# A change to a kernel

A Trainium2 kernel in raw Bass. Each change is traced through the code before it is run; then its result is given, and at the end why.

## The inputs

From the reference program:

~~~python
kernel_name = 'mk_seq_preln_d2_jaxref_r8_03c967'
~~~

The reference program's inputs, by name, type and shape:

~~~text
L0_attn_x: float32 [8, 512, 256]
L0_attn_W_dt: float32 [256, 256]
L0_attn_b_dt: float32 [256]
L0_attn_W_B: float32 [256, 256]
L0_attn_W_C: float32 [256, 256]
L0_attn_A_log: float32 [256]
L0_attn_D_skip: float32 [256]
L0_ffn_router_weight: float32 [64, 256]
L0_ffn_gate_up_proj: float32 [64, 256, 192]
L0_ffn_down_proj: float32 [64, 96, 256]
L1_attn_Wq: float32 [256, 2048]
L1_attn_bq: float32 [2048]
L1_attn_Wkd: float32 [256, 64]
L1_attn_bkd: float32 [64]
L1_attn_Wku: float32 [64, 1024]
L1_attn_bku: float32 [1024]
L1_attn_Wo: float32 [2048, 256]
L1_attn_bo: float32 [256]
L1_ffn_gate_W_packed: int32 [2048, 128]
L1_ffn_gate_scales: float32 [2048, 8]
L1_ffn_up_W_packed: int32 [2048, 128]
L1_ffn_up_scales: float32 [2048, 8]
L1_ffn_down_W_packed: int32 [256, 1024]
L1_ffn_down_scales: float32 [256, 64]
~~~

## The kernel

This version passes the check below. Parts that the changes do not touch are left out, as marked.

~~~python
from contextlib import ExitStack
import numpy as np
import concourse.bass as bass
from concourse import mybir
F32 = mybir.dt.float32
BF16 = mybir.dt.bfloat16
F16 = mybir.dt.float16
I32 = mybir.dt.int32
ALU = mybir.AluOpType
ACT = mybir.ActivationFunctionType
AX = mybir.AxisListType
ds = bass.ds
P = 128
NB, S, D = 8, 512, 256
T = NB * S
TT = S // P
DC = D // P
# ... lines 18 to 23 left out
NH, HD, NKV, LAT, SELD, SELK = 16, 128, 4, 64, 64, 64
# ... lines 25 to 43 left out
def stage1(nc, a, acc, xg, slots):
    xa = acc[0]
    with ExitStack() as st:
        sp = Space(nc, st, "s1_")
        sb, sem = sp.sb, sp.sem
        ident = sb("ident", [P, P])
# ... lines 50 to 103 left out
        before = sb("before", [P, NE], BF16)
# ... lines 105 to 153 left out
        o_done = sem("o_done")
# ... lines 155 to 208 left out
        def _(sy):
# ... lines 210 to 218 left out
            with sy.Fori(0, NB // 2) as i:
                for u in range(2):
                    sy.wait_ge(x_free, seq(i, u) + 1)
                    sy.dma_start(xb[:, u], one(x_v[ds(seq(i, u), 1)])).then_inc(x_in[u], 16)
            sy.wait_ge(blank_out, 16 * (NCH - 1))
        @block.gpsimd
        def _(po):
            po.sem_inc(x_free, 2)
            po.memset(blank[:], 0.0).then_inc(blank_done, 1)
            po.memset(ident[:], 0.0).then_inc(consts_pool, 1)
# ... lines 229 to 246 left out
            def front(n, u, m):
                po.wait_ge(veps_done, n)
                po.tensor_tensor(rstd[:], veps[:], half_neg[:], ALU.pow).then_inc(rstd_done, 1)
                po.wait_ge(xn_done, n)
                po.wait_ge(x_in[u], m * 16)
                po.tensor_tensor(xd[:, u], xn[:, u], dskip[:].unsqueeze(1).broadcast_to([P, TT, D]),
                                 ALU.mult).then_inc(dx_done, 1)
                po.wait_ge(dx_done, n)
                po.tensor_tensor(xd[:, u], xd[:, u], xb[:, u], ALU.add).then_inc(xd_done, 1)
                po.wait_ge(xd_done, n)
                po.sem_inc(x_free, 1)
                if not first(n):
                    po.wait_ge(h_done, (n - 1) * DC)
                for c in range(DC):
                    po.wait_ge(ub_done, (n - 1) * DC + c + 1)
                    po.tensor_tensor(ux[:, c], ub[:, c], xnt[:, c], ALU.mult).then_inc(ux_done, 1)
# ... lines 263 to 275 left out
        def _(ac):
# ... lines 277 to 281 left out
            def front(n, u, m):
                k = (n - 1) * DC
                if not first(n):
                    ac.wait_ge(ux_done, k)
                    ac.wait_ge(h_done, k)
                for c in range(DC):
                    ac.wait_ge(t_done, k + c + 1)
                    ac.copy(xnt[:, c], bank_t[c][:]).then_inc(xnt_done, 1)
                for c in range(DC):
                    ac.wait_ge(d_done, k + c + 1)
                    ac.activation(z[:, c], bank_d[c][:], ACT.Identity, bias=b_dt[:, c:c + 1]).then_inc(z_done, 1)
                for c in range(DC):
                    ac.wait_ge(z_done, k + c + 1)
                    ac.activation(az[:, c], z[:, c], ACT.Abs).then_inc(az_done, 1)
                for c in range(DC):
                    ac.wait_ge(az_done, k + c + 1)
                    ac.activation(ez[:, c], az[:, c], ACT.Exp, scale=-1.0).then_inc(ez_done, 1)
                for c in range(DC):
                    ac.wait_ge(ez_done, k + c + 1)
                    ac.activation(lz[:, c], ez[:, c], ACT.Ln, bias=1.0).then_inc(lz_done, 1)
                for c in range(DC):
                    ac.wait_ge(dt_done, k + c + 1)
                    ac.activation(abar[:, c], dt[:, c], ACT.Exp, scale=a_neg[:, c:c + 1]).then_inc(abar_done, 1)
            def back(n, u):
                for c in range(DC):
                    ac.wait_ge(t2_done, (n - 1) * DC + c + 1)
                    ac.copy(xn2t[:, c], bank_t[c][:]).then_inc(xn2t_done, 1)
# ... lines 309 to 312 left out
                ac.dma_start(one(xg_v[ds(n - 1, 1)]), rows[:]).then_inc(rows_out, 16)
                ac.dma_start(one(xa_v[ds(n - 1, 1)]), x1[:]).then_inc(xa_out, 16)
# ... lines 315 to 325 left out
        def _(pe):
            pe.wait_ge(consts_in, 16 * 7)
            pe.wait_ge(consts_pool, 13)
            def front(n, u, m):
                k = (n - 1) * DC
                pe.wait_ge(xn_done, n)
                for c in range(DC):
                    for t in range(TT):
                        mm = pe.transpose(bank_t[c][:, t * P:(t + 1) * P], xn[:, u, t, c * P:(c + 1) * P], ident[:])
                    mm.then_inc(t_done, 1)
                pe.wait_ge(xnt_done, k + DC)
                if not first(n):
                    pe.wait_ge(z_done, k)
                    pe.wait_ge(ub_done, k)
                    pe.wait_ge(acc_free, n - 1)
                for w, banks, done in ((w_dt, bank_d, d_done), (w_b, bank_b, b_done)):
                    for m in range(DC):
                        for c in range(DC):
                            mm = pe.matmul(banks[m][:], w[:, c, m * P:(m + 1) * P], xnt[:, c],
                                           start=(c == 0), stop=(c == DC - 1))
                        mm.then_inc(done, 1)
            def back(n, u):
# ... lines 348 to 350 left out
                for half in range(2):
# ... lines 352 to 356 left out
                    mm.then_inc(o_done, 1)
# ... lines 358 to 381 left out
                for half in range(2):
                    for gg in range(EG // 2):
                        g = half * (EG // 2) + gg
                        for t in range(TT):
                            mm = pe.matmul(bank_b[half][:, gg * 128:(gg + 1) * 128],
# ... lines 387 to 390 left out
            front(1, 0, 1)
            with pe.Fori(0, NB // 2 - 1) as i:
                for u in range(2):
                    front(seq(i, u) + 2, 1 - u, i + 1 + u)
                    back(seq(i, u) + 1, u)
            front(NB, 1, NB // 2)
# ... lines 397 to 399 left out
            for lo in range(LO):
                mm = pe.matmul(bank_t[0][:, 0:2 * NE], spread[:, lo],
                               slot_m[:, :, :, lo, :].rearrange("p g v e -> p v e g"),
                               start=(lo == 0), stop=(lo == LO - 1))
            mm.then_inc(fin_pe, 1)
        @block.vector
        def _(ve):
# ... lines 407 to 416 left out
            ve.tensor_reduce(same_e[:], ident[:].rearrange("p (h j) -> p j h", j=LO), AX.X, ALU.add).then_inc(same_done, 1)
            def alone(ve):
                ve.nop(nofuse=True)
            def norm(src, st_, mv_, ve_, rs_, dst, n, sems):
                s_stat, s_mv, s_ve, s_rs, s_out = sems
                for t in range(TT):
                    ve.bn_stats(st_[:, t], src(t)).then_inc(s_stat, 1)
                for t in range(TT):
                    ve.wait_ge(s_stat, (n - 1) * TT + t + 1)
                    alone(ve)
                    ve.bn_aggr(mv_[:, t], st_[:, t]).then_inc(s_mv, 1)
                ve.wait_ge(s_mv, n * TT)
                ve.tensor_scalar(ve_[:], mv_[:, :, 1], EPS, None, ALU.add).then_inc(s_ve, 1)
# ... lines 430 to 433 left out
            def front(n, u, m):
                k = (n - 1) * DC
                ve.wait_ge(x_in[u], m * 16)
                norm(lambda t: xb[:, u, t], stat, mv, veps, rstd, lambda t: xn[:, u, t], n,
                     (stat_done, mv_done, veps_done, rstd_done, xn_done))
                for c in range(DC):
                    ve.wait_ge(lz_done, k + c + 1)
                    ve.scalar_tensor_tensor(out=dt[:, c], in0=z[:, c], scalar=0.0, in1=lz[:, c],
                                            op0=ALU.max, op1=ALU.add).then_inc(dt_done, 1)
                for c in range(DC):
                    ve.wait_ge(dt_done, k + c + 1)
                    ve.wait_ge(b_done, k + c + 1)
                    ve.tensor_tensor(ub[:, c], bank_b[c][:], dt[:, c], ALU.mult).then_inc(ub_done, 1)
                for c in range(DC):
                    ve.wait_ge(ux_done, k + c + 1)
                    ve.wait_ge(abar_done, k + c + 1)
                    ve.tensor_tensor_scan(h[:, u, c], abar[:, c], ux[:, c], 0.0, ALU.mult, ALU.add).then_inc(h_done, 1)
            def back(n, u):
# ... lines 452 to 454 left out
                for half in range(2):
                    ve.wait_ge(o_done, (n - 1) * 2 + half + 1)
                    ve.wait_ge(xd_done, n)
                    t0 = half * 2
                    ve.tensor_tensor(x1[:, t0:t0 + 2].rearrange("p t d -> p (t d)"), bank_o[half][:],
                                     xd[:, u, t0:t0 + 2].rearrange("p t d -> p (t d)"), ALU.add).then_inc(x1_done, 1)
# ... lines 461 to 466 left out
                alone(ve)
                for t in range(TT):
                    ve.max(top8[:, t], lg[:, t]).then_inc(top_done, 1)
                for t in range(TT):
                    ve.wait_ge(top_done, (n - 1) * TT + t + 1)
                    alone(ve)
# ... lines 473 to 480 left out
                ve.tensor_reduce(esum[:], es[:], AX.X, ALU.add).then_inc(esum_done, 1)
# ... lines 482 to 487 left out
                ve.scalar_tensor_tensor(out=q0[:].rearrange("p t e -> p (t e)"), in0=sel[:].rearrange("p t e -> p (t e)"),
                                        scalar=-1024.0, in1=bank_o[1][:, 0:TT * NE], op0=ALU.mult, op1=ALU.add)\
                    .then_inc(q0_done, 1)
                ve.tensor_reduce(bsum[:], sel[:].rearrange("p t e -> p e t"), AX.X, ALU.add).then_inc(bsum_done, 1)
                ve.wait_ge(q0_done, n)
                ve.sem_inc(q_free, 1)
                ve.tensor_scalar(qi[:], q0[:], 1023.0, None, ALU.add).then_inc(qi_done, 1)
                ve.wait_ge(bsum_done, n)
                ve.tensor_tensor(before_f[:], before_f[:], bsum[:], ALU.add).then_inc(beforef_done, 1)
# ... lines 497 to 505 left out
                for t in range(TT):
# ... lines 507 to 513 left out
                    ve.tensor_scalar(oh_v[:, t, 1], oh_lo[:], tile_no[:, ds(m, 1)], None, ALU.mult).then_inc(v_done, 1)
                    ve.wait_ge(v_done, 2 * m + 2)
                for half in range(2):
                    ve.wait_ge(inv_done, (n - 1) * 2 + half + 1)
                    part = slot_acc[:, half * (EG // 2):(half + 1) * (EG // 2)].rearrange("p g v l e -> p (g v l e)")
                    ve.tensor_tensor(part, bank_b[half][:], part, ALU.add).then_inc(acc_done, 1)
                ve.wait_ge(acc_done, 2 * n)
                ve.sem_inc(acc_free, 1)
            front(1, 0, 1)
            with ve.Fori(0, NB // 2 - 1) as i:
                for u in range(2):
                    front(seq(i, u) + 2, 1 - u, i + 1 + u)
                    back(seq(i, u) + 1, u)
            front(NB, 1, NB // 2)
# ... lines 528 to 535 left out
            for lo in range(LO):
                ins = ve.tensor_copy(spread[:, lo, :, lo], same_hi[:])
# ... lines 538 to 541 left out
            ve.scalar_tensor_tensor(out=tid[:], in0=tokf[:, 1], scalar=float(P), in1=tokf[:, 0],
                                    op0=ALU.mult, op1=ALU.add).then_inc(fin, 1)
            ve.tensor_scalar(emp[:], tokf[:, 0], 0.5, float(2 * T), ALU.is_lt, ALU.mult).then_inc(fin, 1)
            ve.wait_ge(fin, 5)
            ve.tensor_scalar(gf[:], tid[:], -1.0, 0.0, ALU.add, ALU.max).then_inc(fin, 1)
            ve.scalar_tensor_tensor(out=sf[:], in0=tid[:], scalar=-1.0, in1=emp[:], op0=ALU.add, op1=ALU.add)\
# ... lines 548 to 554 left out
def stage2(nc, a, acc, xg, slots, wffn):
    R = 4
    PIECE = 3 * FN // NE
    with ExitStack() as st:
        sp = Space(nc, st, "s2_")
        sb, sem = sp.sb, sp.sem
        ident = sb("ident2", [P, P])
# ... lines 562 to 608 left out
        def known(e):
            return isinstance(e, int)
# ... lines 611 to 624 left out
        def _(sy):
            def load(e, j):
                sy.dma_start(w_gu[:, j], gu_v[ds(e, 1)].rearrange("o p c f -> (o p) c f")).then_inc(w_in[j], 16)
                sy.dma_start(w_dn[0:FF, j], dn_v[ds(e, 1)].rearrange("o f d -> (o f) d")).then_inc(w_in[j], 16)
# ... lines 629 to 638 left out
        def _(po):
            po.memset(ident[:], 0.0).then_inc(id0, 1)
            po.wait_ge(id0, 1)
            po.affine_select(out=ident[:], in_=ident[:], compare_op=ALU.not_equal, fill=1.0, base=0,
# ... lines 643 to 648 left out
            def scatter(e, j, i):
# ... lines 650 to 654 left out
                po.indirect_dma_start(acc[c], bass.IndirectOffsetOnAxis(ap=sidx[:, j], axis=0), ys[:, j], None,
                                      bounds_check=T - 1, oob_is_err=False, compute_op=ALU.add)\
# ... lines 657 to 667 left out
        def _(ac):
            def turned(e, j):
                ac.wait_ge(t_done, e + 1)
                ac.copy(xet[:, j % 2].rearrange("p c s -> p (c s)"), bank_t[j % 2][:, 0:DC * P]).then_inc(xet_done, 1)
# ... lines 672 to 674 left out
            def weigh(e, j):
                ac.wait_ge(y_done, e + 1)
                ac.activation(ys[:, j], bank_y[j % 2][:, 0:D], ACT.Copy, scale=xe[:, j, ds(e + D, 1)])\
                    .then_inc(ys_done, 1)
            def step(e, j, i):
                if not known(e) or e + 2 < NE:
                    turned(e + 2, j + 2)
# ... lines 682 to 685 left out
            turned(0, 0)
            turned(1, 1)
# ... lines 688 to 690 left out
        def _(pe):
            pe.wait_ge(id_done, 1)
            def turn(e, j, i):
                pe.wait_ge(xe_in[j % R], i * 16 + 16)
                for c in range(DC):
                    mm = pe.transpose(bank_t[j % 2][:, c * P:(c + 1) * P], xe[:, j % R, c * P:(c + 1) * P], ident[:])
                mm.then_inc(t_done, 1)
# ... lines 698 to 710 left out
            def step(e, j, i):
                if not known(e) or e + 2 < NE:
                    turn(e + 2, j + 2, i + (j + 2) // R)
# ... lines 714 to 716 left out
            turn(0, 0, 0)
            turn(1, 1, 0)
# ... lines 719 to 721 left out
        def _(ve):
            def gather_index(e, j):
                ve.tensor_copy(gidx[:, j], slots[:, ds(e, 1), 0]).then_inc(gidx_done, 1)
            def scatter_index(e, j):
                ve.tensor_copy(sidx[:, j], slots[:, ds(e, 1), 1]).then_inc(sidx_done, 1)
# ... lines 727 to 730 left out
            def dequantise(e):
                w = codes[:, ds(e * PIECE, PIECE)]
# ... lines 733 to 737 left out
                ve.tensor_scalar(va[:], mag[:], 2.0, -8.0, ALU.mult, ALU.add).then_inc(va_done, 1)
                ve.tensor_scalar(vd[:], sgn[:], -0.25, 1.0, ALU.mult, ALU.add).then_inc(vd_done, 1)
                ve.wait_ge(va_done, e + 1)
                ve.scalar_tensor_tensor(out=vb[:], in0=mag[:], scalar=-2.0, in1=va[:], op0=ALU.add, op1=ALU.max)\
# ... lines 742 to 749 left out
                ve.tensor_tensor(wffn[:, :, ds(e * PIECE, PIECE)], va[:],
                                 scales[:, ds(e * PIECE, PIECE)].unsqueeze(1).broadcast_to([P, 2, PIECE]),
# ... lines 752 to 768 left out
def stage3(nc, a, acc, wffn, out):
    H2 = HD // 2
    QS = float(HD) ** -0.5
    AUG = LAT + 1
    WIDE = S + (TT - 1) * P
    with ExitStack() as st:
        sp = Space(nc, st, "s3_")
        sb, sem = sp.sb, sp.sem
        ident = sb("ident3", [P, P])
# ... lines 778 to 780 left out
        wq = sb("wq", [P, DC, NH * HD])
        wqs = sb("wqs", [P, 4, DC, HD])
        wst = sb("wst", [P, 4, 2, 2, P])
        wqsel = sb("wqsel", [P, DC, SELD])
        wkd = sb("wkd", [P, DC, LAT])
        wkk = sb("wkk", [P, NKV, HD])
        wksel = sb("wksel", [P, SELD])
        bq = sb("bq", [P, NH])
        bk = sb("bk", [P, NKV])
        bkd = sb("bkd", [P, 1])
        bqsel = sb("bqsel", [P, 1])
        bksel = sb("bksel", [P, 1])
        rcos = sb("rcos", [P, S])
        rsin = sb("rsin", [P, S])
        wvo = sb("wvo", [P, NH // 2, D])
        obias = sb("obias", [P, D])
        bv_sb = sb("bv_sb", [P, NKV])
# ... lines 798 to 800 left out
        bnbuf4 = sb("bnbuf4", [P, TT, 6])
        mv3 = sb("mv3", [P, TT, 2])
        mv4 = sb("mv4", [P, TT, 2])
# ... lines 804 to 809 left out
        xo = sb("xo", [P, TT, D])
        x4 = sb("x4", [P, TT, D])
        xn4 = sb("xn4", [P, TT, D])
        xn3t = sb("xn3t", [P, DC, S])
        xn4t = sb("xn4t", [P, 2, S])
        kvdt = sb("kvdt", [P, S])
        kva = sb("kva", [P, TT, AUG])
        qsel = sb("qsel", [P, S])
        ksel = sb("ksel", [P, S])
        qst = sb("qst", [P, P])
        kr = sb("kr", [P, NKV, S])
        qa = sb("qa", [P, S])
        qb = sb("qb", [P, S])
# ... lines 823 to 831 left out
        ym = sb("ym", [P, TT, NH, LAT])
        gl, it = pr[:, 0:2], pr[:, 2:4]
        yt = qr[:].rearrange("p j n -> p (j n)").rearrange("p (s c q) -> p s c q", s=2, c=NH // 2)
        sr = sm
        eq, eo = pt[:, 0], pt[:, 1]
        ka, kb = qa, qb
        xs, ob = xin[0], xn4
        bvb = xn4[:, 0:2].rearrange("p t d -> p (t d)").rearrange("p (g q) -> p g q", g=NKV)
        bo_sb = x4[:, 0]
        wvt_sb = x4[:, 1].rearrange("p (g l) -> p g l", g=NKV)
        wo_sb = ym[:].rearrange("p t h l -> p (t h l)").rearrange("p (h d) -> p h d", h=NH)
        bq_ = sp.banks("bank3_q", 2)
        bs = sp.banks("bank3_s", 2)
        bp = sp.banks("bank3_p", 2)
        by = sp.banks("bank3_y", 2)
        names = """w3_in c0 c3 wvt_done wvo_done ob_ready obias_done xs_done xt_done stat3 agg3 ve3 rs3 xn3_done xo_done
            t3_done xn3t_done kvd_done kvdt_done kvt_done kva_done qk_done qksel_done k_done krope_a krope_done kr_done
            q_done qrope_a qrope_done qr_done s_done ttr_done exp_done tp_done pte_done pv_done rec_done norm_done
            yt_done yte_done o_done x4_done stat4 agg4 ve4 rs4 xn4_done t4_done xn4t_done
# ... lines 851 to 853 left out
        (w3_in, c0, c3, wvt_done, wvo_done, ob_ready, obias_done, xs_done, xt_done, stat3, agg3, ve3, rs3, xn3_done, xo_done,
         t3_done, xn3t_done, kvd_done, kvdt_done, kvt_done, kva_done, qk_done, qksel_done, k_done, krope_a,
         krope_done, kr_done, q_done, qrope_a, qrope_done, qr_done, s_done, ttr_done, exp_done, tp_done, pte_done,
         pv_done, rec_done, norm_done, yt_done, yte_done, o_done, x4_done, stat4, agg4, ve4, rs4, xn4_done,
# ... lines 858 to 867 left out
        def quads(eng, step):
            with eng.Fori(0, 3) as g:
                for j in range(4):
                    step(g, j)
            for j in range(4):
# ... lines 873 to 878 stand in the diff
            return [(o, TT - 1 - o) for o in range(TT)]
        block = nc.Block()
        block.__enter__()
        @block.sync
        def _(sy):
            for dst, src in ((wq[:], a["wq"].rearrange("(c p) n -> p c n", p=P)),
                             (wqsel[:], a["wqsel"].rearrange("(c p) n -> p c n", p=P)),
                             (wkd[:], a["L1_attn_Wkd"].rearrange("(c p) n -> p c n", p=P)),
                             (wkk[0:LAT], a["wkk"].rearrange("l (g n) -> l g n", g=NKV)),
                             (wksel[0:LAT], a["wksel"]),
                             (bq[:], a["bq"]), (bk[:], a["bk"]), (bkd[0:LAT], a["bkd"]),
                             (bqsel[0:SELD], a["bqsel"]), (bksel[0:SELD], a["bksel"]),
# ... lines 891 to 895 left out
            def load_x(b):
                if not isinstance(b, int):
                    sy.wait_ge(xo_done, b)
                    sy.wait_ge(xn3_done, b)
                for c in range(NCH):
                    sy.dma_start(xin[c][:], one(acc_v[c][ds(b, 1)])).then_inc(x_in[c], 16)
            def stage_q(g, j):
                sy.dma_start(wqs[:, j], wq[:, :, ds((g * 4 + j) * HD, HD)]).then_inc(wq_in[j], 16)
            def stage_ffn(g, j):
                for w in range(2):
                    sy.dma_start(wst[:, j, w], wffn[:, :, ds(w * FN + (g * 4 + j) * P, P)]).then_inc(wst_in[j], 16)
# ... lines 907 to 912 left out
            def sequence(b, more):
                if more:
# ... lines 915 to 919 left out
                if more:
# ... lines 921 to 927 left out
                if more:
# ... lines 929 to 932 left out
                sy.dma_start(one(out_v[ds(b, 1)]), ob[:]).then_inc(out_done, 16)
# ... lines 934 to 938 left out
        def _(po):
            po.memset(ident[:], 0.0).then_inc(c0, 1)
# ... lines 941 to 947 left out
            po.affine_select(out=ident[:], in_=ident[:], compare_op=ALU.not_equal, fill=1.0, base=0,
# ... lines 949 to 952 left out
                             base=(TT - 1) * P, pattern=[[-1, WIDE]], channel_multiplier=1).then_inc(c3, 1)
            po.sem_inc(qr_done, 1)
            po.sem_inc(kr_done, 1)
# ... lines 956 to 969 stand in the diff
                po.tensor_tensor(qr[:, j], qa[:], qb[:], ALU.add).then_inc(qr_done, 1)
            def attention(b):
                with po.Fori(0, 4) as g:
                    for j in range(4):
                        rotate(b, g, j)
            def second_norm(b):
                po.wait_ge(ve4, b + 1)
# ... lines 977 to 988 stand in the diff
        def _(ac):
            ac.sem_inc(exp_done, 2)
            ac.sem_inc(pte_done, 2)
            ac.sem_inc(yte_done, 2)
            ac.sem_inc(gelu_done, 2)
            ac.wait_ge(w3_in, 16 * N_W)
            for hp in range(NH // 2):
                ac.wait_ge(wvt_done, hp + 1)
                ac.copy(wvo[0:LAT, hp], bs[hp % 2][0:LAT, 0:D])
                ac.copy(wvo[LAT:P, hp], bs[hp % 2][0:LAT, D:2 * D]).then_inc(wvo_done, 1)
            def front(b):
# ... lines 1000 to 1011 stand in the diff
                ac.wait_ge(ms_done, b * 4 + i + 1)
                ac.wait_ge(qksel_done, b * 2 + 2)
                ac.copy(qst[0:SELD], qsel[0:SELD, ds(i * P, P)]).then_inc(qst_done, 1)
            def exponents(b, g, j, o):
# ... lines 1016 to 1018 left out
                ac.activation(pr[:, t, 0:n], sm[:, o % 2, 0:n], ACT.Exp, bias=nm[:, o % 2], scale=-1.0)\
                    .then_inc(exp_done, 1)
            def head(b, g, j):
                k = (b * 16 + g * 4 + j) * 4
                for o, t in tiles():
                    n = (t + 1) * P
                    ac.wait_ge(tp_done, k + o + 1)
                    ac.wait_ge(pv_done, k + o + 1)
                    ac.copy(pt[:, o % 2, 0:n], bp[o % 2][:, 0:n]).then_inc(pte_done, 1)
                    if o > 0 and following(g, j):
# ... lines 1029 to 1041 stand in the diff
                    ac.copy(xn4t[:, c], bp[c][:]).then_inc(xn4t_done, 1)
            def gelu(b, g, j):
                f = b * 16 + g * 4 + j
                ac.wait_ge(g_done, f + 1)
# ... lines 1046 to 1063 stand in the diff
                        select_query(b + 1, g)
                    gelu(b, g, j)
                quads(ac, chunk)
            with ac.Fori(0, NB - 1) as b:
# ... lines 1068 to 1070 left out
        def _(pe):
            pe.sem_inc(pv_done, 2)
            pe.sem_inc(o_done, 2)
# ... lines 1074 to 1077 left out
            for hp in range(NH // 2):
                if hp >= 2:
                    pe.wait_ge(wvo_done, hp - 1)
                for i in range(2):
                    h = hp * 2 + i
                    mm = pe.matmul(bs[hp % 2][0:LAT, i * D:(i + 1) * D], wvt_sb[:, h // G], wo_sb[:, h],
                                   start=(i == 0), stop=True, skip_group_check=True)
                mm.then_inc(wvt_done, 1)
            pe.wait_ge(ob_ready, NKV)
            for h in range(NH):
                mm = pe.matmul(bp[0][:, 0:D], bvb[:, h // G], wo_sb[:, h], start=(h == 0), stop=(h == NH - 1))
            mm.then_inc(ob_ready, 1)
            def front(b):
                pe.wait_ge(xn3_done, b + 1)
                for c in range(DC):
# ... lines 1093 to 1118 stand in the diff
                alone(pe)
                pe.matmul(bs[0][:], qst[0:SELD], ksel[0:SELD], start=True, stop=True).then_inc(ms_done, 1)
            def query(b, g, j):
                m = b * 16 + g * 4 + j
# ... lines 1123 to 1129 stand in the diff
                m = b * 16 + g * 4 + j
                n = (t + 1) * P
                if o == 0:
                    pe.wait_ge(qr_done, m + 1 + 1)
                pe.wait_ge(ttr_done, m * 4 + o + 1)
                pe.matmul(bs[o % 2][:, 0:n], qr[:, j, t * P:(t + 1) * P],
                          kr[:, ds(g, 1), 0:n].rearrange("p o n -> p (o n)"), start=True, stop=True)\
                    .then_inc(s_done, 1)
            def head(b, g, j):
                m = b * 16 + g * 4 + j
                k = m * 4
                def transpose(o, t):
                    pe.wait_ge(exp_done, k + o + 1 + 2)
                    pe.wait_ge(pte_done, k + o + 1)
                    for i in range(t + 1):
                        mm = pe.transpose(bp[o % 2][:, i * P:(i + 1) * P], pr[:, t, i * P:(i + 1) * P], ident[:])
                    mm.then_inc(tp_done, 1)
# ... lines 1147 to 1154 left out
                if not (isinstance(g, int) and g == 3 and j >= 2):
                    query(b, g + (j + 2) // 4, (j + 2) % 4)
                for o, t in tiles():
                    transpose(o, t)
                    if following(g, j):
                        scores(b, *following(g, j), o)
# ... lines 1161 to 1188 stand in the diff
                    for t in range(TT):
                        mm = pe.transpose(bp[c][:, t * P:(t + 1) * P], xn4[:, t, c::2], ident[:])
                    mm.then_inc(t4_done, 1)
                pe.wait_ge(xn4t_done, b * 2 + 2)
                for c in range(2):
                    pe.matmul(bp[c][:], zero_w[:], zero_m[:], start=True, stop=False, skip_group_check=True)
            def gate_up(b, g, j):
# ... lines 1196 to 1199 left out
                for w, banks, done in ((0, bq_, g_done), (1, by, u_done)):
# ... lines 1201 to 1203 left out
            def down(b, g, j):
                f = b * 16 + g * 4 + j
                pe.wait_ge(inter_done, f + 1 + 2)
                at = 2 * FN + (g * 2 + j // 2) * D
                for t in range(TT):
                    mm = pe.matmul(bp[t // 2][:, (t % 2) * D:(t % 2 + 1) * D], it[:, j % 2, t * P:(t + 1) * P],
                                   wffn[:, j % 2, ds(at, D)], start=False, stop=False, skip_group_check=True)
# ... lines 1211 to 1236 stand in the diff
                    pe.wait_ge(qksel_done, b * 2 + 4)
                    pe.wait_ge(kva_done, b + 2)
                gate_up(b, 0, 0)
                def chunk(g, j):
                    if j == 0 and more:
# ... lines 1242 to 1247 stand in the diff
                sequence(b, True)
            sequence(NB - 1, False)
        @block.vector
        def _(ve):
            ve.sem_inc(xs_done, 1)
            ve.sem_inc(x4_done, 2)
            ve.sem_inc(krope_done, 2)
            ve.sem_inc(qrope_done, 2)
# ... lines 1256 to 1263 left out
            for g in range(NKV):
                ve.tensor_copy(bvb[:, g], bv_sb[:, g:g + 1].broadcast_to([P, P])).then_inc(ob_ready, 1)
            ve.wait_ge(ob_ready, NKV + 1)
            ve.tensor_tensor(obias[:], bp[0][:, 0:D], bo_sb, ALU.add)\
                .then_inc(obias_done, 1)
            def sum_stats(b, t):
# ... lines 1270 to 1272 left out
                ins = ve.tensor_tensor(xs[:, t], xin[0][:, t], xin[1][:, t], ALU.add)
# ... lines 1274 to 1277 left out
                ve.bn_stats(bnbuf[:, t], xs[:, t]).then_inc(stat3, 1)
                ve.wait_ge(stat3, b * 4 + t + 1)
                alone(ve)
                ve.bn_aggr(mv3[:, t], bnbuf[:, t]).then_inc(agg3, 1)
            def first_norm(b):
                ve.wait_ge(agg3, b * 4 + 4)
                ve.tensor_scalar(veps3[:], mv3[:, :, 1], EPS, None, ALU.add).then_inc(ve3, 1)
# ... lines 1285 to 1288 left out
            def rotary(src, bias, ta, tb, done_a, done, n):
                ve.scalar_tensor_tensor(out=ta[:], in0=src[:], scalar=bias(0, P), in1=rcos[:], op0=ALU.add, op1=ALU.mult)\
                    .then_inc(done_a, 1)
                ve.scalar_tensor_tensor(out=tb[H2:P], in0=src[0:H2], scalar=bias(0, H2), in1=rsin[0:H2], op0=ALU.add,
# ... lines 1293 to 1300 stand in the diff
                    rotary(bq_[g % 2], lambda lo, hi: bk[lo:hi, g:g + 1], ka, kb, krope_a, krope_done, n)
            def query(b, g, j):
# ... lines 1303 to 1309 stand in the diff
                n = (t + 1) * P
                ve.wait_ge(s_done, k + o + 1)
                ve.wait_ge(exp_done, k + o + 1)
                alone(ve)
                ve.tensor_tensor_reduce(sm[:, o % 2, 0:n], bs[o % 2][:, 0:n], mask[:, t, 0:n], -QS, 3.0e38,
                                        ALU.add, ALU.min, nm[:, o % 2]).then_inc(ttr_done, 1)
            def head(b, g, j):
                m = b * 16 + g * 4 + j
                k = m * 4
                if not (isinstance(g, int) and g == 3 and j >= 2):
                    query(b, g + (j + 2) // 4, (j + 2) % 4)
# ... lines 1321 to 1323 left out
                ve.wait_ge(pv_done, k + 4 + 2)
                y = by[j % 2][:, 0:TT * AUG].rearrange("p (t l) -> p t l", l=AUG)
                ve.wait_ge(norm_done, m + 2)
                ve.reciprocal(rec[:], y[:, :, LAT]).then_inc(rec_done, 1)
# ... lines 1328 to 1345 stand in the diff
                ve.wait_ge(out_done, b * 16 + 16)
                for t in range(TT):
                    ins = ve.tensor_scalar(xn4[:, t], x4[:, t], mv4[:, t, 0:1], rstd4[:, t:t + 1], ALU.subtract, ALU.mult)
                ins.then_inc(xn4_done, 1)
            def select_start(b, i):
                ve.wait_ge(ms_done, b * 4 + i + 1 + 1)
                ve.tensor_tensor(s0[:], bs[0][:], causal[:, ds((TT - 1) * P - i * P, S)], ALU.add).then_inc(s0_done, 1)
            def select_round(b, i, r):
# ... lines 1354 to 1359 left out
                alone(ve)
                ve.max(m8[:], src).then_inc(mx_done, 1)
                ve.wait_ge(mx_done, n + 1)
                alone(ve)
                ve.match_replace(sr[:, r % 2], m8[:], src, GONE).then_inc(mr_done, 1)
            def select_end(b, i):
# ... lines 1366 to 1369 left out
                ve.tensor_tensor(eo, eq, offdiag[:, ds((TT - 1) * P - i * P, S)], ALU.mult).then_inc(eo_done, 1)
                ve.wait_ge(eo_done, n)
                ve.tensor_tensor(mask[:, ds(i, 1)].rearrange("p o n -> p (o n)"), eo,
                                 causal[:, ds((TT - 1) * P - i * P, S)], ALU.add).then_inc(mask_done, 1)
            def hidden(b, g, j):
                f = b * 16 + g * 4 + j
                ve.wait_ge(u_done, f + 1)
                ve.wait_ge(gelu_done, f + 1 + 2)
                ve.wait_ge(dn_done, f + 1)
                ve.tensor_tensor(it[:, j % 2], by[j % 2][:], gl[:, j % 2], ALU.mult).then_inc(inter_done, 1)
# ... lines 1380 to 1395 stand in the diff
                    head(b, g, j)
                    if more and isinstance(g, int):
                        sum_stats(b + 1, j)
# ... lines 1399 to 1411 stand in the diff
                        if j == 3:
                            select_end(b + 1, g)
                quads(ve, chunk)
                ve.wait_ge(dn_done, b * 16 + 16 + 2)
                ve.wait_ge(out_done, b * 16 + 16)
                for half in range(2):
                    t0 = half * 2
                    ve.tensor_tensor(ob[:, t0:t0 + 2].rearrange("p t d -> p (t d)"), bp[half][:],
                                     x4[:, t0:t0 + 2].rearrange("p t d -> p (t d)"), ALU.add).then_inc(fo_done, 1)
# ... lines 1421 to 1425 left out
def lay_out(inputs):
# ... lines 1427 to 1442 left out
    kd = NKV * HD
    a["wq"] = t["L1_attn_Wq"].reshape(D, NH, HD)[:, :, pair].reshape(D, NH * HD)
    a["wqsel"] = t["L1_attn_Wq"][:, :SELD]
    a["wkk"] = wku[:, :kd].reshape(LAT, NKV, HD)[:, :, pair].reshape(LAT, kd)
    a["wksel"] = wku[:, :SELD]
    a["wvt"] = wku[:, kd:].reshape(LAT, NKV, HD).transpose(2, 1, 0)
    a["bq"] = t["L1_attn_bq"].reshape(NH, HD)[:, pair].T
    a["bk"] = bku[:kd].reshape(NKV, HD)[:, pair].T
    a["bv"] = bku[kd:].reshape(NKV, HD).T
    a["bkd"] = t["L1_attn_bkd"][:, None]
    a["bqsel"] = t["L1_attn_bq"][:SELD, None]
    a["bksel"] = bku[:SELD, None]
# ... lines 1455 to 1485 left out
~~~

## The check

Each version is built for the chip and then run in the instruction-level simulator with its race detector on. The run must end, and the outputs must be finite and agree with the reference within bounds. A version can fail by a data race, a semaphore race, a deadlock, NaN or inf, wrong values, a read of memory that it has not written, or a refusal by the build. The simulator fills memory that was never written with NaN and refuses most reads of bytes that still belong to an earlier tile.

## Change 1, to the kernel above

~~~diff
--- before.py
+++ after.py
@@ -873,6 +873,10 @@
                 step(3, j)
         def alone(eng):
             eng.nop(nofuse=True)
+        def query_bank(g, j):
+            return bs[1] if isinstance(g, int) and g == 0 and j < 2 else bq_[j % 2]
+        def early(g, j):
+            return j // 2 if isinstance(g, int) and g == 3 and j % 2 == 0 else None
         def following(g, j):
             return None if isinstance(g, int) and g == 3 and j == 3 else (g + (j + 1) // 4, (j + 1) % 4)
         def tiles():
@@ -956,14 +960,14 @@
             def first_norm(b):
                 po.wait_ge(ve3, b + 1)
                 po.tensor_tensor(rstd3[:], veps3[:], half_neg[:], ALU.pow).then_inc(rs3, 1)
-            def front(b):
+            def keys(b, g):
+                po.wait_ge(krope_done, b * 4 + g + 1 + 2)
+                po.tensor_tensor(kr[:, g], ka[:], kb[:], ALU.add).then_inc(kr_done, 1)
+            def residual(b):
                 po.wait_ge(x4_done, b * 4 + 2)
                 po.wait_ge(xs_done, b + 2)
                 po.tensor_tensor(xo[:], xs[:], obias[:].unsqueeze(1).broadcast_to([P, TT, D]), ALU.add)\
                     .then_inc(xo_done, 1)
-                for g in range(NKV):
-                    po.wait_ge(krope_done, b * 4 + g + 1 + 2)
-                    po.tensor_tensor(kr[:, g], ka[:], kb[:], ALU.add).then_inc(kr_done, 1)
             def rotate(b, g, j):
                 c = g * 4 + j
                 po.wait_ge(qrope_done, b * 16 + c + 1 + 2)
@@ -977,12 +981,18 @@
                 po.tensor_tensor(rstd4[:], veps4[:], half_neg[:], ALU.pow).then_inc(rs4, 1)
             po.wait_ge(obias_done, 1)
             first_norm(0)
-            front(0)
+            for g in range(NKV):
+                keys(0, g)
+            residual(0)
             with po.Fori(0, NB - 1) as b:
                 attention(b)
                 first_norm(b + 1)
+                keys(b + 1, 0)
+                keys(b + 1, 1)
                 second_norm(b)
-                front(b + 1)
+                keys(b + 1, 2)
+                keys(b + 1, 3)
+                residual(b + 1)
             attention(NB - 1)
             second_norm(NB - 1)
         @block.scalar
@@ -1000,12 +1010,13 @@
                 for c in range(DC):
                     ac.wait_ge(t3_done, b * 2 + c + 1)
                     ac.copy(xn3t[:, c], bq_[c][:]).then_inc(xn3t_done, 1)
-            def front2(b):
+            def latents(b):
                 ac.wait_ge(kvd_done, b + 1)
                 ac.activation(kvdt[0:LAT], by[0][0:LAT, :], ACT.Identity, bias=bkd[0:LAT]).then_inc(kvdt_done, 1)
+            def selectors(b):
                 ac.wait_ge(qk_done, b + 1)
-                ac.activation(qsel[0:SELD], bs[0][0:SELD, :], ACT.Identity, bias=bqsel[0:SELD]).then_inc(qksel_done, 1)
-                ac.activation(ksel[0:SELD], bs[1][0:SELD, :], ACT.Identity, bias=bksel[0:SELD]).then_inc(qksel_done, 1)
+                ac.activation(qsel[0:SELD], bq_[0][0:SELD, :], ACT.Identity, bias=bqsel[0:SELD]).then_inc(qksel_done, 1)
+                ac.activation(ksel[0:SELD], bq_[1][0:SELD, :], ACT.Identity, bias=bksel[0:SELD]).then_inc(qksel_done, 1)
                 ac.wait_ge(kvt_done, b + 1)
                 ac.copy(kva[:, :, 0:LAT], by[1][:, 0:TT * LAT].rearrange("p (t l) -> p t l", l=LAT)).then_inc(kva_done, 1)
             def select_query(b, i):
@@ -1029,13 +1040,12 @@
                         exponents(b, *following(g, j), o - 1)
                 if following(g, j):
                     exponents(b, *following(g, j), TT - 1)
-            def turned(b):
-                for t in range(TT):
-                    for half in range(2):
-                        ac.wait_ge(yt_done, b * 8 + t * 2 + half + 1)
-                        ac.wait_ge(o_done, b * 4 + t + 1)
-                        ac.copy(yt[:, t % 2, half * 4:half * 4 + 4].rearrange("p c q -> p (c q)"), bp[half][:])\
-                            .then_inc(yte_done, 1)
+            def turned(b, t):
+                for half in range(2):
+                    ac.wait_ge(yt_done, b * 8 + t * 2 + half + 1)
+                    ac.wait_ge(o_done, b * 4 + t + 1)
+                    ac.copy(yt[:, t % 2, half * 4:half * 4 + 4].rearrange("p c q -> p (c q)"), bp[half][:])\
+                        .then_inc(yte_done, 1)
             def turned4(b):
                 for c in range(2):
                     ac.wait_ge(t4_done, b * 2 + c + 1)
@@ -1046,18 +1056,24 @@
                 ac.wait_ge(inter_done, f + 1)
                 ac.activation(gl[:, j % 2], bq_[j % 2][:], ACT.Gelu_apprx_tanh).then_inc(gelu_done, 1)
             front(0)
-            front2(0)
+            latents(0)
+            selectors(0)
             with ac.Fori(0, TT) as i:
                 select_query(0, i)
             def sequence(b, more):
                 for o in range(TT):
                     exponents(b, 0, 0, o)
                 quads(ac, lambda g, j: head(b, g, j))
+                turned(b, 0)
+                turned(b, 1)
                 if more:
                     front(b + 1)
-                turned(b)
+                turned(b, 2)
                 if more:
-                    front2(b + 1)
+                    latents(b + 1)
+                turned(b, 3)
+                if more:
+                    selectors(b + 1)
                 turned4(b)
                 def chunk(g, j):
                     if j == 0 and more:
@@ -1093,26 +1109,26 @@
                     for t in range(TT):
                         mm = pe.transpose(bq_[c][:, t * P:(t + 1) * P], xn3[:, t, c * P:(c + 1) * P], ident[:])
                     mm.then_inc(t3_done, 1)
-            def front2(b):
+            def latents(b):
                 pe.wait_ge(xn3t_done, b * 2 + 2)
                 alone(pe)
                 for c in range(DC):
                     mm = pe.matmul(by[0][0:LAT, :], wkd[:, c], xn3t[:, c], start=(c == 0), stop=(c == DC - 1))
                 mm.then_inc(kvd_done, 1)
-                pe.wait_ge(x4_done, b * 4 + 2)
-                alone(pe)
-                for c in range(DC):
-                    pe.matmul(bs[0][0:SELD, :], wqsel[:, c], xn3t[:, c], start=(c == 0), stop=(c == DC - 1))
+            def selectors(b):
+                for c in range(DC):
+                    pe.matmul(bq_[0][0:SELD, :], wqsel[:, c], xn3t[:, c], start=(c == 0), stop=(c == DC - 1))
                 pe.wait_ge(kvdt_done, b + 1)
                 alone(pe)
-                pe.matmul(bs[1][0:SELD, :], wksel[0:LAT], kvdt[0:LAT], start=True, stop=True).then_inc(qk_done, 1)
+                pe.matmul(bq_[1][0:SELD, :], wksel[0:LAT], kvdt[0:LAT], start=True, stop=True).then_inc(qk_done, 1)
                 for t in range(TT):
                     mm = pe.transpose(by[1][:, t * LAT:(t + 1) * LAT], kvdt[0:LAT, t * P:(t + 1) * P], ident[0:LAT, 0:LAT])
                 mm.then_inc(kvt_done, 1)
-                for g in range(NKV):
-                    pe.wait_ge(krope_done, b * 4 + g + 1)
-                    alone(pe)
-                    pe.matmul(bq_[g % 2][:], wkk[0:LAT, g], kvdt[0:LAT], start=True, stop=True).then_inc(k_done, 1)
+            def keys(b, g):
+                pe.wait_ge(qksel_done, b * 2 + 2)
+                pe.wait_ge(krope_done, b * 4 + g + 1)
+                alone(pe)
+                pe.matmul(bq_[g % 2][:], wkk[0:LAT, g], kvdt[0:LAT], start=True, stop=True).then_inc(k_done, 1)
             def select_scores(b, i):
                 pe.wait_ge(qst_done, b * 4 + i + 1)
                 pe.wait_ge(s0_done, b * 4 + i + 1)
@@ -1123,7 +1139,7 @@
                 pe.wait_ge(wq_in[j], (b * 4 + g) * 16 + 16)
                 pe.wait_ge(qrope_done, m + 1)
                 for c in range(DC):
-                    mm = pe.matmul(bq_[j % 2][:], wqs[:, j, c], xn3t[:, c], start=(c == 0), stop=(c == DC - 1))
+                    mm = pe.matmul(query_bank(g, j)[:], wqs[:, j, c], xn3t[:, c], start=(c == 0), stop=(c == DC - 1))
                 mm.then_inc(q_done, 1)
             def scores(b, g, j, o):
                 t = TT - 1 - o
@@ -1161,28 +1177,42 @@
                     if o > 0:
                         values(*tiles()[o - 1])
                 values(*tiles()[TT - 1])
-            def output(b):
+            def turn(b, t):
+                for half in range(2):
+                    pe.wait_ge(yte_done, b * 8 + t * 2 + half + 1)
+                    for c in range(4):
+                        hp = half * 4 + c
+                        mm = pe.transpose(bp[half][:, c * P:(c + 1) * P],
+                                          ym[:, t, hp * 2:hp * 2 + 2].rearrange("p h l -> p (h l)"), ident[:])
+                    mm.then_inc(yt_done, 1)
+            def project(b, t):
+                pe.wait_ge(yte_done, b * 8 + t * 2 + 2 + 2)
+                pe.wait_ge(x4_done, b * 4 + t + 1)
+                for hp in range(NH // 2):
+                    mm = pe.matmul(bs[t % 2][:, 0:D], yt[:, t % 2, hp], wvo[:, hp], start=(hp == 0),
+                                   stop=(hp == NH // 2 - 1))
+                mm.then_inc(o_done, 1)
+            def output(b, more):
                 pe.wait_ge(norm_done, b * 16 + 16 + 2)
-                def turn(t):
-                    for half in range(2):
-                        pe.wait_ge(yte_done, b * 8 + t * 2 + half + 1)
-                        for c in range(4):
-                            hp = half * 4 + c
-                            mm = pe.transpose(bp[half][:, c * P:(c + 1) * P],
-                                              ym[:, t, hp * 2:hp * 2 + 2].rearrange("p h l -> p (h l)"), ident[:])
-                        mm.then_inc(yt_done, 1)
-                def project(t):
-                    pe.wait_ge(yte_done, b * 8 + t * 2 + 2 + 2)
-                    pe.wait_ge(x4_done, b * 4 + t + 1)
-                    for hp in range(NH // 2):
-                        mm = pe.matmul(bs[t % 2][:, 0:D], yt[:, t % 2, hp], wvo[:, hp], start=(hp == 0),
-                                       stop=(hp == NH // 2 - 1))
-                    mm.then_inc(o_done, 1)
-                turn(0)
-                for t in range(1, TT):
-                    turn(t)
-                    project(t - 1)
-                project(TT - 1)
+                turn(b, 0)
+                turn(b, 1)
+                project(b, 0)
+                if more:
+                    front(b + 1)
+                turn(b, 2)
+                project(b, 1)
+                if more:
+                    latents(b + 1)
+                turn(b, 3)
+                project(b, 2)
+                if more:
+                    selectors(b + 1)
+                    keys(b + 1, 0)
+                    keys(b + 1, 1)
+                project(b, 3)
+                if more:
+                    keys(b + 1, 2)
+                    keys(b + 1, 3)
             def turn4(b):
                 pe.wait_ge(xn4_done, b + 1)
                 for c in range(2):
@@ -1211,26 +1241,25 @@
                 mm.then_inc(dn_done, 1)
             pe.wait_ge(obias_done, 1)
             front(0)
-            front2(0)
+            latents(0)
+            selectors(0)
+            for g in range(NKV):
+                keys(0, g)
             with pe.Fori(0, TT) as i:
                 select_scores(0, i)
+            query(0, 0, 0)
+            query(0, 0, 1)
             def sequence(b, more):
                 alone(pe)
                 pe.wait_ge(kr_done, b * 4 + 4 + 1)
                 pe.wait_ge(kva_done, b + 1)
                 pe.wait_ge(s0_done, b * 4 + 4 + 1)
-                query(b, 0, 0)
-                query(b, 0, 1)
+                for o in range(TT):
+                    scores(b, 0, 0, o)
                 pe.wait_ge(fo_done, b * 2 + 2)
                 alone(pe)
-                for o in range(TT):
-                    scores(b, 0, 0, o)
                 quads(pe, lambda g, j: head(b, g, j))
-                if more:
-                    front(b + 1)
-                output(b)
-                if more:
-                    front2(b + 1)
+                output(b, more)
                 turn4(b)
                 if more:
                     pe.wait_ge(krope_done, b * 4 + 4 + 4 + 2)
@@ -1242,6 +1271,8 @@
                         select_scores(b + 1, g)
                     if not (isinstance(g, int) and g == 3 and j == 3):
                         gate_up(b, g + (j + 1) // 4, (j + 1) % 4)
+                    if more and early(g, j) is not None:
+                        query(b + 1, 0, early(g, j))
                     down(b, g, j)
                 quads(pe, chunk)
             with pe.Fori(0, NB - 1) as b:
@@ -1293,8 +1324,8 @@
                                         op1=ALU.mult).then_inc(done_a, 1)
                 ve.scalar_tensor_tensor(out=tb[0:H2], in0=src[H2:P], scalar=bias(H2, P), in1=rsin[H2:P], op0=ALU.add,
                                         op1=ALU.mult).then_inc(done, 1)
-            def keys(b):
-                for g in range(NKV):
+            def keys(b, *groups):
+                for g in groups:
                     n = b * 4 + g
                     ve.wait_ge(k_done, n + 1)
                     ve.wait_ge(kr_done, n + 1)
@@ -1303,7 +1334,7 @@
                 n = b * 16 + g * 4 + j
                 ve.wait_ge(q_done, n + 1)
                 ve.wait_ge(qr_done, n + 1)
-                rotary(bq_[j % 2], lambda lo, hi: bq[lo:hi, ds(g * 4 + j, 1)], qa, qb, qrope_a, qrope_done, n)
+                rotary(query_bank(g, j), lambda lo, hi: bq[lo:hi, ds(g * 4 + j, 1)], qa, qb, qrope_a, qrope_done, n)
             def masked(b, g, j, o):
                 k = (b * 16 + g * 4 + j) * 4
                 t = TT - 1 - o
@@ -1328,18 +1359,17 @@
                 ve.wait_ge(rec_done, m + 1)
                 ve.tensor_tensor(ym[:, :, ds(g * 4 + j, 1)].rearrange("p t o l -> p t (o l)"), y[:, :, 0:LAT],
                                  rec[:].unsqueeze(2).broadcast_to([P, TT, LAT]), ALU.mult).then_inc(norm_done, 1)
-            def residual(b):
-                ve.wait_ge(xo_done, b + 1)
-                for t in range(TT):
-                    ve.wait_ge(o_done, b * 4 + t + 1 + 2)
-                    ve.tensor_tensor(x4[:, t], bs[t % 2][:, 0:D], xo[:, t], ALU.add).then_inc(x4_done, 1)
-                for t in range(TT):
-                    ve.wait_ge(x4_done, b * 4 + t + 1 + 2)
-                    ve.bn_stats(bnbuf4[:, t], x4[:, t]).then_inc(stat4, 1)
-                for t in range(TT):
-                    ve.wait_ge(stat4, b * 4 + t + 1)
-                    alone(ve)
-                    ve.bn_aggr(mv4[:, t], bnbuf4[:, t]).then_inc(agg4, 1)
+            def residual(b, t):
+                if t == 0:
+                    ve.wait_ge(xo_done, b + 1)
+                ve.wait_ge(o_done, b * 4 + t + 1 + 2)
+                ve.tensor_tensor(x4[:, t], bs[t % 2][:, 0:D], xo[:, t], ALU.add).then_inc(x4_done, 1)
+                ve.wait_ge(x4_done, b * 4 + t + 1 + 2)
+                ve.bn_stats(bnbuf4[:, t], x4[:, t]).then_inc(stat4, 1)
+                ve.wait_ge(stat4, b * 4 + t + 1)
+                alone(ve)
+                ve.bn_aggr(mv4[:, t], bnbuf4[:, t]).then_inc(agg4, 1)
+            def second_norm(b):
                 ve.wait_ge(agg4, b * 4 + 4)
                 ve.tensor_scalar(veps4[:], mv4[:, :, 1], EPS, None, ALU.add).then_inc(ve4, 1)
                 ve.wait_ge(rs4, b + 1)
@@ -1380,16 +1410,16 @@
             for t in range(TT):
                 sum_stats(0, t)
             first_norm(0)
-            keys(0)
+            keys(0, *range(NKV))
             with ve.Fori(0, TT) as i:
                 select_start(0, i)
                 for r in range(SELK // 8):
                     select_round(0, i, r)
                 select_end(0, i)
+            query(0, 0, 0)
+            query(0, 0, 1)
             def sequence(b, more):
                 ve.wait_ge(mask_done, b * 4 + 4)
-                query(b, 0, 0)
-                query(b, 0, 1)
                 for o in range(TT):
                     masked(b, 0, 0, o)
                 def step(g, j):
@@ -1399,13 +1429,20 @@
                 quads(ve, step)
                 if more:
                     first_norm(b + 1)
-                residual(b)
+                for t in range(TT - 1):
+                    residual(b, t)
                 if more:
-                    keys(b + 1)
+                    keys(b + 1, 0, 1)
+                residual(b, TT - 1)
+                second_norm(b)
+                if more:
+                    keys(b + 1, 2, 3)
                 def chunk(g, j):
                     if j == 0 and more:
                         select_start(b + 1, g)
                     hidden(b, g, j)
+                    if more and early(g, j) is not None:
+                        query(b + 1, 0, early(g, j))
                     if more:
                         for r in range(j * 2, j * 2 + 2):
                             select_round(b + 1, g, r)
~~~

### Trace

1. The diff, hunk by hunk.
- Helpers: `query_bank` sends queries (0,0) and (0,1) to `bs[1]`; `early` picks chunks (3,0) and (3,2).
- Pool: `front` splits into `keys(b, g)` (`krope_done`, `kr_done`, `ka`, `kb`, `kr`) and `residual` (`xo`, `xo_done`), in a new order.
- Scalar: `front2` becomes `latents` and `selectors`; the latter reads `bq_[0]` and `bq_[1]` in place of `bs`. `turned` goes tile by tile.
- Tensor: `latents`, `selectors`, `keys`, `turn` and `project` are interleaved in `output`. The `x4_done` wait before the selector matmuls goes, and `keys` gains a `qksel_done` wait. Queries (0,0) and (0,1) move to the prologue and to the last chunks, ahead of `wait_ge(kr_done, b * 4 + 4 + 1)`.
- Vector: `keys` takes groups, `residual` takes a tile, `second_norm` is separate, and the two queries move to the same places.

2. Selector banks. PE `selectors` writes `bq_[0]` after `latents` has waited `xn3t_done, b * 2 + 2`, so both Scalar copies out of `bq_` are complete. `bq_[1]` is covered by the same wait. Keys overwrite these banks after `qksel_done, b * 2 + 2`: two increments per sequence, so for b=0 the value 2 means both activations are complete. The dropped `x4_done` wait protected `bs`, which the selectors no longer touch.

3. Key banks. `krope_done` starts at 2. PE `keys(0,0)` waits 1 and `keys(0,1)` waits 2, both satisfied. `keys(0,2)` waits 3, so key 0's rotation is complete before `bq_[0]` is rewritten. `keys(0,3)` waits 4, which covers key 1. The two-bank rotation holds.

4. Can the interleaving of `output` deadlock? For b=0:
- `project(0,3)` waits `x4_done` 4, that is the initial 2 plus tiles 0 and 1. Vector runs residuals 0 to 2 before its keys, so this arrives.
- PE `keys(1,0)` and `keys(1,1)` wait `krope_done` 5 and 6, which are 2 plus the four keys of sequence 0 at most.
- Vector `keys(1,1)` waits `kr_done` 6: the initial 1 plus five, the fifth from Pool's `keys(1,0)`. Pool puts that before `second_norm(0)`.
- `keys(1,2)` on Vector needs Pool's `keys(1,1)`, which also precedes `second_norm(0)`.
- Scalar's order `turned` 0, 1, `front`, `turned` 2, `latents`, `turned` 3, `selectors` matches PE's order.
No cycle shows in the printed lines.

5. `xo`. Pool's `residual(1)` waits `x4_done` 6, that is 2 plus the four tiles of sequence 0, so Vector's last read of `xo` is complete before the rewrite.

6. Query banks: does anything stop query (0,1) from overwriting query (0,0)? Before, they went to `bq_[0]` and `bq_[1]`. Now `query_bank(0, 0)` and `query_bank(0, 1)` are both `bs[1]`. PE's guard is `pe.wait_ge(qrope_done, m + 1)`, and Vector starts that semaphore with `ve.sem_inc(qrope_done, 2)`.
- Prologue `query(0, 0, 0)`: m=0, waits 1, passes; writes `bs[1]`; `q_done` becomes 1.
- Prologue `query(0, 0, 1)`: m=1, waits 2, which the initial value already meets. No completed rotation is demanded. With `start=(c == 0)` it overwrites `bs[1]`.
- The other wait, `wq_in[j]`, concerns only the weight load, not Vector's read.
Vector's `rotary(query_bank(g, j), ...)` for query (0,0) waits `q_done` 1 and `qr_done` 1, then reads `bs[1]`. Its wait does not order it against the second PE write, and PE waits on nothing Vector signals after the read. The guard is a distance-two guard, while the bank now repeats at distance one.

7. How likely is the overlap? PE finishes `select_scores(0, 3)` and goes straight into both queries. Vector still has `select_start`, eight rounds and `select_end` for the fourth tile before it reaches `query(0, 0, 0)`. So PE will ordinarily have put query 1 into `bs[1]` before query 0 is read, and query 0 gets query 1's numbers. Whatever the timing, read and write are unordered. The Trainium skill's PSUM page says that a TensorE write and a VectorE read of one bank and quadrant at once are an error the hardware does not arbitrate, so software must order them.

8. The same pair in the loop. For b=0, PE issues `query(1,0,0)` in chunk (3,0) and `query(1,0,1)` in chunk (3,2). Between them, `down(0,3,1)` waits `inter_done` from Vector's `hidden(0,3,1)`, which follows Vector's `query(1,0,0)`. With Vector in order, its read is behind that increment. The steady state is held by this chain; only the prologue lacks one.

9. `bs[1]` against other users. `select_scores` and `select_start` use `bs[0]`. The first `scores` on `bs[1]` (o=1) follows the o=0 call's wait `qr_done, m + 1 + 1`, which covers only query 0; its `ttr_done` wait is met by a starting value in lines not fully shown. For b=0, query 1's rotary read of `bs[1]` is therefore not evidently ordered before that score write either.

10. `ka, kb = qa, qb`. Pool's `keys(0, 3)` reads `qa` and `qb`, increments `kr_done` to 5, and the old PE waited `kr_done, b * 4 + 4 + 1` before any query. Now Vector's prologue `query(0, 0, 0)` writes `qa` after `qr_done` 1, the initial value. Vector's last `kr_done` wait was 4, which covers key 2 only, and PE's prologue queries wait on no `kr_done`. Nothing printed in the selection loop waits for Pool's fourth add. In time it is far away, but in order it is another unguarded pair.

11. Legality. The rotary still has one PSUM operand, now `bs[1]` in place of `bq_`, with the same shape and partitions. The selector matmuls keep 64 partitions of one bank. No build refusal appears.

12. Weighing. The certain fault is step 6: in the prologue PE's write of query 1 into `bs[1]` is ordered by no wait after Vector's read of query 0, on every schedule. Step 10 is a second race on `qa` and `qb`. Wrong values would also follow, but the race detector should report first. The forecast is a data race.

Verdict before the run: it fails with a data race (chance of passing: 3 in 100).

### Result

The version failed with a data race.

~~~text
PsumBankConflict: PSUM bank conflict (core 0): DVE READ(bank3_s1) and the earlier PE WRITE(bank3_s1) both use PSUM bank 3, partitions 0-31, and nothing orders them: the earlier instruction is PE instruction #1205 and engine DVE is only synchronized with PE instructions through #1203.
Prior Instruction I-4147 :  PE Matmult out=[dt.float32@bank3_s1_set:[[512, 128], [1, 512]]] in=[dt.float32@xn3t_set+512:[[1024, 128], [1, 512]], dt.float32@wqs_set+384:[[1024, 128], [1, 128]]] start_tensor_calc=False stop_tensor_calc=True tile_size=(128, 128) tile_position=(0, 0)  update:S[s3_q_done]++1
Current Instruction I-6057 : DVE TensorScalarPtr wait:S[s3_qr_done]>=1 out=[dt.float32@qa_set:[[512, 128], [1, 512]]] in=[dt.float32@bank3_s1_set:[[512, 128], [1, 512]], dt.float32@bq_set:[[16, 128], [1, 1]], dt.float32@rcos_set:[[512, 128], [1, 512]]] op0=AluOpType.add reverse0=False op1=AluOpType.mult reverse1=False apply_transpose=False is_tensor_scalar_addr=False is_scalar_tensor_tensor=True is_tensor_tensor_scan=False negate_second_output=False  update:S[s3_qrope_a]++1
~~~

## Trying a fix

Step 6 found this: PE instruction #1205 is the prologue's `query(0, 0, 1)`, writing `bank3_s1`, while DVE, synchronized only through #1203, reads it for query 0. The same missing order in step 9 (the score write) and step 10 (`qa`, `qb`) is mended too.

~~~diff
--- before.py
+++ after.py
@@ -1138,5 +1138,5 @@
                 m = b * 16 + g * 4 + j
                 pe.wait_ge(wq_in[j], (b * 4 + g) * 16 + 16)
-                pe.wait_ge(qrope_done, m + 1)
+                pe.wait_ge(qrope_done, m + 2 if isinstance(g, int) and g == 0 and j == 1 else m + 1)
                 for c in range(DC):
                     mm = pe.matmul(query_bank(g, j)[:], wqs[:, j, c], xn3t[:, c], start=(c == 0), stop=(c == DC - 1))
@@ -1255,4 +1255,5 @@
                 pe.wait_ge(kva_done, b + 1)
                 pe.wait_ge(s0_done, b * 4 + 4 + 1)
+                pe.wait_ge(qrope_done, b * 16 + 2 + 2)
                 for o in range(TT):
                     scores(b, 0, 0, o)
@@ -1335,4 +1336,6 @@
                 ve.wait_ge(q_done, n + 1)
                 ve.wait_ge(qr_done, n + 1)
+                if isinstance(g, int) and g == 0 and j == 0:
+                    ve.wait_ge(kr_done, b * 4 + 4 + 1)
                 rotary(query_bank(g, j), lambda lo, hi: bq[lo:hi, ds(g * 4 + j, 1)], qa, qb, qrope_a, qrope_done, n)
             def masked(b, g, j, o):
~~~

At b=0, value 3 of `qrope_done` requires rotation 0 before query 1 is written, value 4 requires rotation 1 before the scores, and `kr_done` 5 requires Pool's fourth add before `qa` is rewritten. None of these signals depends on the waiting instruction, so no cycle shows. The main risk is the left-out Sync staging of `wqs`, which must deliver the next sequence's weights before its last chunks; a deadlock or race may be hidden there. Chance of passing: 75 in 100.

The patched version passed the check.

The pass confirms that the raised count in PE's `query` and the two added waits close the race and bring no deadlock; the patched version was not run on a chip. The patch cures the fault and keeps the hoisted queries. The `qrope_done` wait in `sequence` stands before the o=0 score, which writes `bs[0]`, so it gives up that score's overlap with query 1's rotation; before o=1 would do. The waits for steps 9 and 10 were not tested alone.

## Why change 1 failed

The deciding rule is in the message and in the Trainium skill's PSUM page: software must order a TensorE write and a VectorE read of one bank and quadrant. Before the change, `bq_[j % 2]` put consecutive queries in alternate banks, where a distance-two guard suffices. A chip would be harmed: query (0,0) can be overwritten before it is read, and an overlap raises `PSUM_COLLISION`.

The trace in hindsight. Step 6 decided it, with the right pair, bank and count.

The message settles the prologue pair and the order that step 7 expected, PE's write before Vector's read. Wrong values were not shown by a run.

Steps 9 and 10 named further unordered pairs that the message does not reach. The patched version orders both, but no run shows either as a failure by itself. Its `kr_done` wait stands in `query`, so it also orders Pool's fourth key add before the hoisted query of each later sequence, which step 10 did not discuss.

Step 9 leaned on a `ttr_done` start value that is left out. Step 8's chain rests on the start value of `inter_done`, also left out.

To carry over. When a change moves consecutive producers from alternating buffers (here PSUM banks) to one, recount the primed semaphore guard at the new reuse distance, with the first trips' numbers. When work is hoisted above a wait, list every buffer that wait protected, aliases such as `ka, kb = qa, qb` included.
